# First version of a fused layer-norm, rotary linear-attention and gated-FFN kernel with hand-placed semaphores across five engines

A Trainium2 kernel in raw Bass, reviewed for correctness before it was run.

## The reference

~~~python
import numpy as np
import jax
import jax.numpy as jnp
def _softmax(x, axis=-1):
    return jax.nn.softmax(x, axis=axis)
def _gelu(x):
    return jax.nn.gelu(x, approximate=True)
def _silu(x):
    return jax.nn.silu(x)
def _sigmoid(x):
    return jax.nn.sigmoid(x)
def _layernorm(x, axis=-1, eps=1e-05):
    m = jnp.mean(x, axis=axis, keepdims=True)
    v = jnp.var(x, axis=axis, keepdims=True)
    return (x - m) / jnp.sqrt(v + eps)
def _scatter_add(tgt, idx, src, axis=0):
    return tgt.at[idx].add(src)
def _segment_sum(src, seg, n):
    return jax.ops.segment_sum(src, seg, n)
kernel_name = 'mk_prb_d1_jaxref_r8_8a7146'
def setup_inputs(seed: int=0):
    np.random.seed(seed)
    _w = jnp.asarray
    def _L0_attn_setup():
        import math
        import jax, jax.numpy as jnp
        import numpy as np
        N_HEAD = 16
        def _rope_cos_sin(l, head_dim):
            scale = jnp.arange(0, head_dim, 2, dtype=jnp.float32)[:head_dim // 2]
            freqs = 1.0 / 10000.0 ** scale
            angles = jnp.arange(l, dtype=jnp.float32)[:, None] * freqs[None, :]
            return (jnp.cos(angles), jnp.sin(angles))
        def _rope_apply(x, cos, sin):
            b, l, h, hd = x.shape
            xp = x.astype(jnp.float32).reshape(b, l, h, hd // 2, 2)
            xr, xi = (xp[..., 0], xp[..., 1])
            c = cos[None, :, None, :]
            s = sin[None, :, None, :]
            out_r = xr * c - xi * s
            out_i = xr * s + xi * c
            out = jnp.stack([out_r, out_i], axis=-1).reshape(b, l, h, hd)
            return out.astype(x.dtype)
        key = jax.random.key(seed)
        ks = jax.random.split(key, 9)
        b, l, d = (2, 256, 128)
        sc = 1.0 / math.sqrt(d)
        inp = {'x': jax.random.normal(ks[0], (b, l, d), dtype=jnp.float32), 'Wq': jax.random.normal(ks[1], (d, d), dtype=jnp.float32) * sc, 'bq': jnp.zeros((d,), dtype=jnp.float32), 'Wk': jax.random.normal(ks[2], (d, d), dtype=jnp.float32) * sc, 'bk': jnp.zeros((d,), dtype=jnp.float32), 'Wv': jax.random.normal(ks[3], (d, d), dtype=jnp.float32) * sc, 'bv': jnp.zeros((d,), dtype=jnp.float32), 'Wo': jax.random.normal(ks[4], (d, d), dtype=jnp.float32) * sc, 'bo': jnp.zeros((d,), dtype=jnp.float32)}
        return inp
    _L0_attn_in = _L0_attn_setup()
    def _L0_ffn_setup():
        import jax, jax.numpy as jnp
        import numpy as np
        DIM = 128
        HIDDEN = 384
        SCALE = 1.0 / 127.0
        def _dequant(w_int, dtype):
            return w_int.astype(dtype) * jnp.asarray(SCALE, dtype)
        key = jax.random.key(seed)
        k_x, k_g, k_u, k_d = jax.random.split(key, 4)
        x = jax.random.normal(k_x, (4, 256, DIM), dtype=jnp.float32)
        w_gate = jax.random.randint(k_g, (HIDDEN, DIM), -127, 128, dtype=jnp.int32)
        w_up = jax.random.randint(k_u, (HIDDEN, DIM), -127, 128, dtype=jnp.int32)
        w_down = jax.random.randint(k_d, (DIM, HIDDEN), -127, 128, dtype=jnp.int32)
        return {'x': x, 'w_gate': w_gate, 'w_up': w_up, 'w_down': w_down}
    _L0_ffn_in = _L0_ffn_setup()
    _d = {'L0_attn_x': _L0_attn_in['x'], 'L0_attn_Wq': _L0_attn_in['Wq'], 'L0_attn_bq': _L0_attn_in['bq'], 'L0_attn_Wk': _L0_attn_in['Wk'], 'L0_attn_bk': _L0_attn_in['bk'], 'L0_attn_Wv': _L0_attn_in['Wv'], 'L0_attn_bv': _L0_attn_in['bv'], 'L0_attn_Wo': _L0_attn_in['Wo'], 'L0_attn_bo': _L0_attn_in['bo'], 'L0_ffn_w_gate': _L0_ffn_in['w_gate'], 'L0_ffn_w_up': _L0_ffn_in['w_up'], 'L0_ffn_w_down': _L0_ffn_in['w_down']}
    _x0 = _d['L0_attn_x']
    _d['L0_attn_x'] = jax.random.normal(jax.random.fold_in(jax.random.key(seed), 1), (8, 256, 128), dtype=_x0.dtype)
    del _x0
    return _d
def reference(L0_attn_x, L0_attn_Wq, L0_attn_bq, L0_attn_Wk, L0_attn_bk, L0_attn_Wv, L0_attn_bv, L0_attn_Wo, L0_attn_bo, L0_ffn_w_gate, L0_ffn_w_up, L0_ffn_w_down):
    def _L0_attn_ref(x, Wq, bq, Wk, bk, Wv, bv, Wo, bo):
        import math
        import jax, jax.numpy as jnp
        import numpy as np
        N_HEAD = 16
        def _rope_cos_sin(l, head_dim):
            scale = jnp.arange(0, head_dim, 2, dtype=jnp.float32)[:head_dim // 2]
            freqs = 1.0 / 10000.0 ** scale
            angles = jnp.arange(l, dtype=jnp.float32)[:, None] * freqs[None, :]
            return (jnp.cos(angles), jnp.sin(angles))
        def _rope_apply(x, cos, sin):
            b, l, h, hd = x.shape
            xp = x.astype(jnp.float32).reshape(b, l, h, hd // 2, 2)
            xr, xi = (xp[..., 0], xp[..., 1])
            c = cos[None, :, None, :]
            s = sin[None, :, None, :]
            out_r = xr * c - xi * s
            out_i = xr * s + xi * c
            out = jnp.stack([out_r, out_i], axis=-1).reshape(b, l, h, hd)
            return out.astype(x.dtype)
        b, l, d = x.shape
        h = N_HEAD
        hd = d // h
        q = (x @ Wq + bq).reshape(b, l, h, hd)
        k = (x @ Wk + bk).reshape(b, l, h, hd)
        v = (x @ Wv + bv).reshape(b, l, h, hd)
        cos, sin = _rope_cos_sin(l, hd)
        q = _rope_apply(q, cos, sin)
        k = _rope_apply(k, cos, sin)
        score = jnp.einsum('blhd,bmhd->bhlm', q, k) / math.sqrt(hd)
        ctx = jnp.einsum('bhlm,bmhd->blhd', score, v).reshape(b, l, d)
        return ctx @ Wo + bo
    def _L0_ffn_ref(x, w_gate, w_up, w_down):
        import jax, jax.numpy as jnp
        import numpy as np
        DIM = 128
        HIDDEN = 384
        SCALE = 1.0 / 127.0
        def _dequant(w_int, dtype):
            return w_int.astype(dtype) * jnp.asarray(SCALE, dtype)
        wg = _dequant(w_gate, x.dtype)
        wu = _dequant(w_up, x.dtype)
        wd = _dequant(w_down, x.dtype)
        gate = jnp.einsum('bsd,hd->bsh', x, wg)
        up = jnp.einsum('bsd,hd->bsh', x, wu)
        h = jax.nn.silu(gate) * up
        return jnp.einsum('bsh,dh->bsd', h, wd)
    x = L0_attn_x
    xn = _layernorm(x, axis=-1)
    x = x + _L0_attn_ref(xn, L0_attn_Wq, L0_attn_bq, L0_attn_Wk, L0_attn_bk, L0_attn_Wv, L0_attn_bv, L0_attn_Wo, L0_attn_bo) + _L0_ffn_ref(xn, L0_ffn_w_gate, L0_ffn_w_up, L0_ffn_w_down)
    return x
_drawn_inputs = setup_inputs
def setup_inputs(seed=0):
    import zlib
    import numpy as np
    out = dict(_drawn_inputs(seed))
    spreads = {'L0_attn_bq': (0.0, 0.8),
     'L0_attn_bk': (0.0, 0.8),
     'L0_attn_bv': (0.0, 0.8),
     'L0_attn_bo': (0.0, 0.8)}
    factors = {}
    for name, (base, spread) in spreads.items():
        noise = np.random.default_rng([zlib.crc32(name.encode()), seed]).standard_normal(out[name].shape)
        drawn = base * np.exp(spread * noise) if base else spread * noise
        out[name] = jnp.asarray(drawn.astype(out[name].dtype))
    for name, factor in factors.items():
        out[name] = (out[name] * factor).astype(out[name].dtype)
    return out
~~~

## The kernel

A first version; none has passed the check yet.

The kernel computes x + attention(layernorm(x)) + FFN(layernorm(x)) for eight sequences, in four chunks of two batches. Because the reference has no softmax, attention is folded into a masked K/V product per batch, multiplied by Wo and then applied to the rotated queries. The large projections use high and low float32r parts to keep fp32 accuracy, and each of the eight PSUM banks has a fixed role. All engines run as a software pipeline ordered by counting semaphores. The last chunk is added and stored in two halves to shorten the tail.

~~~python
import concourse.bass as bass
from concourse import mybir
from contextlib import ExitStack
P = 128
B, L, D = 8, 256, 128
HEADS, HD = 16, 8
PAIRS = HD // 2
HIDDEN = 384
HB = HIDDEN // P
BPC = 2
CHUNKS = B // BPC
HALVES = L // P
TILES = BPC * HALVES
N = TILES * P
SWAP = D // 2
SCALE = 1.0 / 127.0
EPS = 1e-5
def build(nc, x, w_qkv, w_o, b_q, b_kv, b_o, w_ffn, tab_k, tab_q, head_mask, identity, out):
    f32, f32r, i32 = mybir.dt.float32, mybir.dt.float32r, mybir.dt.int32
    ALU = mybir.AluOpType
    ACT = mybir.ActivationFunctionType
    ctx = ExitStack()
    with ctx:
        def sb(name, shape, dt=f32):
            return ctx.enter_context(nc.sbuf_tensor(name, shape, dt))
        def pb(name):
            return ctx.enter_context(nc.psum_tensor(name, [P, N], f32))
        def sem(name):
            return ctx.enter_context(nc.semaphore(name))
        ident = sb("ident", [P, P])
        mask = sb("mask", [P, D])
        rope_k = sb("rope_k", [P, 2, HALVES, D])
        rope_q = sb("rope_q", [P, 2, L])
        wqkv = sb("wqkv", [P, 3 * D])
        wqkv_hi = sb("wqkv_hi", [P, 3 * D], f32r)
        wqkv_lo = sb("wqkv_lo", [P, 3 * D], f32r)
        wo = sb("wo", [P, D])
        bq = sb("bq", [P, 1])
        bo = sb("bo", [P, D])
        bkv = sb("bkv", [P, 2 * D])
        bkv_parts = sb("bkv_parts", [P, 2 * D], f32r)
        ones = sb("ones", [P, P], f32r)
        wf = sb("wf", [P, 3, HIDDEN], i32)
        wf_hi = sb("wf_hi", [P, 3, HIDDEN], f32r)
        wf_lo = sb("wf_lo", [P, 3, HIDDEN], f32r)
        xs = sb("xs", [P, CHUNKS, TILES, D])
        xres = sb("xres", [P, CHUNKS, TILES, D])
        xn = sb("xn", [P, CHUNKS, TILES, D])
        outs = sb("outs", [P, CHUNKS, TILES * D])
        bn = sb("bn", [P, CHUNKS, TILES, 6])
        mv = sb("mv", [P, CHUNKS, TILES, 2])
        minus_half = sb("minus_half", [P, TILES])
        veps = sb("veps", [P, CHUNKS, TILES])
        rstd = sb("rstd", [P, CHUNKS, TILES])
        neg_mean = sb("neg_mean", [P, CHUNKS, TILES])
        shift = sb("shift", [P, CHUNKS, TILES])
        xT_hi = sb("xT_hi", [P, 2, N], f32r)
        xT_lo = sb("xT_lo", [P, 2, N], f32r)
        q_cos = sb("q_cos", [P, 2, N])
        q_sin = sb("q_sin", [P, 2, N])
        k_cos = sb("k_cos", [P, 2, TILES, D])
        k_sin = sb("k_sin", [P, 2, TILES, D])
        k_rot = sb("k_rot", [P, 2, TILES, D])
        v = sb("v", [P, 2, TILES, D])
        kv = sb("kv", [P, BPC, D])
        kvo = sb("kvo", [P, BPC, D])
        kvo_swap = sb("kvo_swap", [P, BPC, D])
        silu = sb("silu", [P, 2, N])
        h = sb("h", [P, 2, N])
        h_hi = sb("h_hi", [P, 2, HB, N], f32r)
        h_lo = sb("h_lo", [P, 2, HB, N], f32r)
        p_gate = [pb("p_gate0"), pb("p_gate1")]
        p_up = [pb("p_up0"), pb("p_up1")]
        p_x = pb("p_x")
        p_kv = [pb("p_kv0"), pb("p_kv1")]
        p_out = pb("p_out")
        x_in = [sem(f"x_in{c}") for c in range(CHUNKS)]
        ident_in, wqkv_in, wo_in, bq_in, bkv_in, bo_in, wf_in, tabk_in, tabq_in, mask_in = (
            sem(n) for n in ("ident_in", "wqkv_in", "wo_in", "bq_in", "bkv_in", "bo_in", "wf_in",
                             "tabk_in", "tabq_in", "mask_in"))
        out_done = sem("out_done")
        consts_set = sem("consts_set")
        bkv_zeroed = sem("bkv_zeroed")
        bkv_hi_done = sem("bkv_hi_done")
        bkv_ready = sem("bkv_ready")
        wqkv_hi_done = sem("wqkv_hi_done")
        wqkv_lo_done = sem("wqkv_lo_done")
        wf_hi_done = sem("wf_hi_done")
        wf_lo_done = sem("wf_lo_done")
        bn_done = sem("bn_done")
        mv_done = sem("mv_done")
        veps_done = sem("veps_done")
        rstd_done = sem("rstd_done")
        shift_done = sem("shift_done")
        xn_done = sem("xn_done")
        xres_done = sem("xres_done")
        xT_made = sem("xT_made")
        xT_hi_done = sem("xT_hi_done")
        xT_lo_done = sem("xT_lo_done")
        q_made = sem("q_made")
        q_rotated = sem("q_rotated")
        kv_made = sem("kv_made")
        v_done = sem("v_done")
        k_parts_done = sem("k_parts_done")
        k_rotated = sem("k_rotated")
        prod_made = sem("prod_made")
        prod_masked = sem("prod_masked")
        kvo_made = sem("kvo_made")
        kvo_done = sem("kvo_done")
        gu_made = sem("gu_made")
        silu_done = sem("silu_done")
        h_done = sem("h_done")
        h_hi_done = sem("h_hi_done")
        h_lo_done = sem("h_lo_done")
        out_made = sem("out_made")
        out_added = sem("out_added")
        block = ctx.enter_context(nc.Block())
        x_view = x.rearrange("(c b) (p h) d -> c p b (h d)", b=BPC, h=HALVES)
        out_view = out.rearrange("(c b) (p h) d -> c p b (h d)", b=BPC, h=HALVES)
        @block.sync
        def _(sp):
            def load_x(c):
                sp.dma_start(xs[:, c].rearrange("p (b h) d -> p b (h d)", b=BPC), x_view[c]).then_inc(x_in[c], 16)
            load_x(0)
            sp.dma_start(wqkv[:], w_qkv).then_inc(wqkv_in, 16)
            sp.dma_start(wf[:], w_ffn).then_inc(wf_in, 16)
            load_x(1)
            sp.dma_start(rope_q[:], tab_q).then_inc(tabq_in, 16)
            load_x(2)
            load_x(3)
            for c in range(CHUNKS):
                halves = 2 if c == CHUNKS - 1 else 1
                for s in range(halves):
                    sp.wait_ge(out_added, c + s + 1)
                    nb = BPC // halves
                    sp.dma_start(out_view[c][:, s * nb:(s + 1) * nb],
                                 outs[:, c].rearrange("p (b m) -> p b m", b=BPC)[:, s * nb:(s + 1) * nb]
                                 ).then_inc(out_done, 16)
            sp.wait_ge(out_done, 16 * (CHUNKS + 1))
        @block.gpsimd
        def _(pool):
            nc.gpsimd.memset(bkv[:], 0.0).then_inc(bkv_zeroed, 1)
            nc.gpsimd.memset(minus_half[:], -0.5).then_inc(consts_set, 1)
            nc.gpsimd.memset(ones[:].bitcast(f32), 1.0).then_inc(consts_set, 1)
            nc.gpsimd.memset(bkv_parts[:].bitcast(f32), 0.0).then_inc(consts_set, 1)
            def spread(c):
                pool.wait_ge(mv_done, TILES * (c + 1))
                nc.gpsimd.tensor_scalar(veps[:, c], mv[:, c, :, 1], EPS, None, ALU.add).then_inc(veps_done, 1)
                nc.gpsimd.tensor_scalar(neg_mean[:, c], mv[:, c, :, 0], -1.0, None, ALU.mult).then_inc(veps_done, 1)
                pool.wait_ge(veps_done, 2 * c + 2)
                if c == 0:
                    pool.wait_ge(consts_set, 1)
                nc.gpsimd.tensor_tensor(rstd[:, c], veps[:, c], minus_half[:], ALU.pow).then_inc(rstd_done, 1)
                pool.wait_ge(rstd_done, c + 1)
                nc.gpsimd.tensor_tensor(shift[:, c], neg_mean[:, c], rstd[:, c], ALU.mult).then_inc(shift_done, 1)
            def residual(c):
                if c == 0:
                    pool.wait_ge(bo_in, 16)
                pool.wait_ge(x_in[c], 16)
                nc.gpsimd.tensor_tensor(xres[:, c], xs[:, c],
                                        bo[:].rearrange("p (o d) -> p o d", o=1).to_broadcast([P, TILES, D]),
                                        ALU.add).then_inc(xres_done, 1)
            def rotate_k(c, b):
                pool.wait_ge(k_parts_done, 2 * (BPC * c + b + 1))
                t = slice(HALVES * b, HALVES * (b + 1))
                nc.gpsimd.tensor_tensor(k_rot[:, c % 2, t], k_cos[:, c % 2, t], k_sin[:, c % 2, t],
                                        ALU.add).then_inc(k_rotated, 1)
            def low_h(c, j):
                g = HB * c + j
                pool.wait_ge(h_hi_done, g + 1)
                nc.gpsimd.tensor_tensor(h_lo[:, c % 2, j], h[:, g % 2], h_hi[:, c % 2, j].bitcast(f32),
                                        ALU.subtract).then_inc(h_lo_done, 1)
            spread(0)
            spread(1)
            rotate_k(0, 0)
            rotate_k(0, 1)
            for c in range(CHUNKS):
                low_h(c, 0)
                if c + 2 < CHUNKS:
                    spread(c + 2)
                low_h(c, 1)
                residual(c)
                low_h(c, 2)
                if c + 1 < CHUNKS:
                    rotate_k(c + 1, 0)
                    rotate_k(c + 1, 1)
        @block.scalar
        def _(act):
            act.dma_start(ident[:], identity).then_inc(ident_in, 16)
            act.dma_start(bq[:], b_q).then_inc(bq_in, 16)
            act.wait_ge(bkv_zeroed, 1)
            act.dma_start(bkv[0:1, :], b_kv).then_inc(bkv_in, 16)
            act.dma_start(bkv[32:33, :], b_kv).then_inc(bkv_in, 16)
            act.dma_start(rope_k[:], tab_k).then_inc(tabk_in, 16)
            act.dma_start(mask[:], head_mask).then_inc(mask_in, 16)
            act.dma_start(wo[:], w_o).then_inc(wo_in, 16)
            act.dma_start(bo[:], b_o.to_broadcast([P, D])).then_inc(bo_in, 16)
            def normalise(c):
                act.wait_ge(shift_done, c + 1)
                for t in range(TILES):
                    nc.scalar.activation(xn[:, c, t], xs[:, c, t], ACT.Identity, bias=shift[:, c, t:t + 1],
                                         scale=rstd[:, c, t:t + 1]).then_inc(xn_done, 1)
            def high_xT(c):
                act.wait_ge(xT_made, TILES * (c + 1))
                nc.scalar.activation(xT_hi[:, c % 2], p_x[:], ACT.Copy).then_inc(xT_hi_done, 1)
            def values(c, b):
                act.wait_ge(kv_made, HALVES * (BPC * c + b + 1))
                nc.scalar.activation(v[:, c % 2, HALVES * b:HALVES * (b + 1)],
                                     p_kv[b][:].rearrange("p (t m) -> p t m", t=HALVES)[:, :, D:2 * D],
                                     ACT.Copy).then_inc(v_done, 1)
            def gate(c, j):
                g = HB * c + j
                act.wait_ge(gu_made, g + 1)
                if g >= 2:
                    act.wait_ge(h_done, g - 1)
                nc.scalar.activation(silu[:, g % 2], p_gate[g % 2][:], ACT.Silu, scale=SCALE).then_inc(silu_done, 1)
            def high_h(c, j):
                g = HB * c + j
                act.wait_ge(h_done, g + 1)
                nc.scalar.activation(h_hi[:, c % 2, j], h[:, g % 2], ACT.Copy).then_inc(h_hi_done, 1)
            def products(c):
                act.wait_ge(kvo_made, c + 1)
                pv = p_kv[1][:, 0:BPC * D].rearrange("p (b d) -> p b d", b=BPC)
                nc.scalar.activation(kvo[:], pv, ACT.Copy).then_inc(kvo_done, 1)
                nc.scalar.activation(kvo_swap[0:SWAP], pv[SWAP:D], ACT.Copy).then_inc(kvo_done, 1)
                nc.scalar.activation(kvo_swap[SWAP:D], pv[0:SWAP], ACT.Copy).then_inc(kvo_done, 1)
            act.wait_ge(wqkv_in, 16)
            nc.scalar.activation(wqkv_hi[:], wqkv[:], ACT.Copy).then_inc(wqkv_hi_done, 1)
            normalise(0)
            act.wait_ge(wf_in, 16)
            nc.scalar.activation(wf_hi[:], wf[:], ACT.Copy).then_inc(wf_hi_done, 1)
            high_xT(0)
            values(0, 0)
            values(0, 1)
            normalise(1)
            for c in range(CHUNKS):
                gate(c, 0)
                if c + 1 < CHUNKS:
                    high_xT(c + 1)
                high_h(c, 0)
                gate(c, 1)
                high_h(c, 1)
                gate(c, 2)
                products(c)
                high_h(c, 2)
                if c + 1 < CHUNKS:
                    values(c + 1, 0)
                    values(c + 1, 1)
                if c + 2 < CHUNKS:
                    normalise(c + 2)
        @block.vector
        def _(dve):
            def statistics(c):
                dve.wait_ge(x_in[c], 16)
                for t in range(TILES):
                    nc.vector.bn_stats(bn[:, c, t], xs[:, c, t]).then_inc(bn_done, 1)
                for t in range(TILES):
                    dve.wait_ge(bn_done, TILES * c + t + 1)
                    nc.vector.bn_aggr(mv[:, c, t], bn[:, c, t]).then_inc(mv_done, 1)
            def low_xT(c):
                dve.wait_ge(xT_hi_done, c + 1)
                nc.vector.tensor_tensor(xT_lo[:, c % 2], p_x[:], xT_hi[:, c % 2].bitcast(f32),
                                        ALU.subtract).then_inc(xT_lo_done, 1)
            def rotate_q(c):
                dve.wait_ge(q_made, c + 1)
                for n, dst in enumerate((q_cos, q_sin)):
                    nc.vector.scalar_tensor_tensor(
                        out=dst[:, c % 2].rearrange("p (b l) -> p b l", b=BPC),
                        in0=p_x[:].rearrange("p (b l) -> p b l", b=BPC), scalar=bq[:, 0:1],
                        in1=rope_q[:, n:n + 1, :].to_broadcast([P, BPC, L]),
                        op0=ALU.add, op1=ALU.mult).then_inc(q_rotated, 1)
            def rotate_k(c, b):
                dve.wait_ge(v_done, BPC * c + b + 1)
                t = slice(HALVES * b, HALVES * (b + 1))
                k = p_kv[b][:].rearrange("p (t m) -> p t m", t=HALVES)[:, :, 0:D]
                nc.vector.tensor_tensor(k_cos[:, c % 2, t], k, rope_k[:, 0], ALU.mult).then_inc(k_parts_done, 1)
                for s in range(2):
                    last = nc.vector.tensor_tensor(k_sin[:, c % 2, t, s * SWAP:(s + 1) * SWAP],
                                                   k[:, :, (1 - s) * SWAP:(2 - s) * SWAP],
                                                   rope_k[:, 1, :, s * SWAP:(s + 1) * SWAP], ALU.mult)
                last.then_inc(k_parts_done, 1)
            def hidden(c, j):
                g = HB * c + j
                dve.wait_ge(silu_done, g + 1)
                if g >= 2:
                    dve.wait_ge(h_lo_done, g - 1)
                nc.vector.scalar_tensor_tensor(out=h[:, g % 2], in0=p_up[g % 2][:], scalar=SCALE * SCALE,
                                               in1=silu[:, g % 2], op0=ALU.mult, op1=ALU.mult).then_inc(h_done, 1)
            def keep_heads(c):
                dve.wait_ge(prod_made, c + 1)
                nc.vector.tensor_tensor(kv[:], p_kv[0][:, 0:BPC * D].rearrange("p (b d) -> p b d", b=BPC),
                                        mask[:].rearrange("p (o d) -> p o d", o=1).to_broadcast([P, BPC, D]),
                                        ALU.mult).then_inc(prod_masked, 1)
            def finish(c):
                dve.wait_ge(xres_done, c + 1)
                parts = 2 if c == CHUNKS - 1 else 1
                for s in range(parts):
                    dve.wait_ge(out_made, TILES * c + (s + 1) * TILES // parts)
                    w = slice(s * N // parts, (s + 1) * N // parts)
                    nc.vector.tensor_tensor(outs[:, c, w], p_out[:, w],
                                            xres[:, c].rearrange("p t d -> p (t d)")[:, w],
                                            ALU.add).then_inc(out_added, 1)
            statistics(0)
            dve.wait_ge(wqkv_hi_done, 1)
            nc.vector.tensor_tensor(wqkv_lo[:], wqkv[:], wqkv_hi[:].bitcast(f32),
                                    ALU.subtract).then_inc(wqkv_lo_done, 1)
            dve.wait_ge(bkv_in, 32)
            dve.wait_ge(consts_set, 3)
            nc.vector.tensor_copy(bkv_parts[0:64], bkv[0:64]).then_inc(bkv_hi_done, 1)
            dve.wait_ge(bkv_hi_done, 1)
            nc.vector.tensor_tensor(bkv_parts[32:64], bkv[32:64], bkv_parts[32:64].bitcast(f32),
                                    ALU.subtract).then_inc(bkv_ready, 1)
            statistics(1)
            low_xT(0)
            dve.wait_ge(wf_hi_done, 1)
            nc.vector.tensor_tensor(wf_lo[:], wf[:], wf_hi[:].bitcast(f32), ALU.subtract).then_inc(wf_lo_done, 1)
            dve.wait_ge(bq_in, 16)
            dve.wait_ge(tabq_in, 16)
            rotate_q(0)
            dve.wait_ge(tabk_in, 16)
            rotate_k(0, 0)
            rotate_k(0, 1)
            dve.wait_ge(mask_in, 16)
            for c in range(CHUNKS):
                hidden(c, 0)
                if c + 1 < CHUNKS:
                    low_xT(c + 1)
                hidden(c, 1)
                keep_heads(c)
                if c + 2 < CHUNKS:
                    statistics(c + 2)
                hidden(c, 2)
                if c + 1 < CHUNKS:
                    rotate_q(c + 1)
                    rotate_k(c + 1, 0)
                    rotate_k(c + 1, 1)
                finish(c)
        @block.tensor
        def _(pe):
            def transpose_x(c):
                if c >= 1:
                    pe.wait_ge(q_rotated, 2 * c)
                for t in range(TILES):
                    pe.wait_ge(xn_done, TILES * c + t + 1)
                    nc.tensor.transpose(p_x[:, t * P:(t + 1) * P], xn[:, c, t], ident[:]).then_inc(xT_made, 1)
            def project_q(c):
                pe.wait_ge(xT_lo_done, c + 1)
                xh, xl = xT_hi[:, c % 2], xT_lo[:, c % 2]
                nc.tensor.matmul(p_x[:], wqkv_hi[:, 0:D], xh, start=True, stop=False)
                nc.tensor.matmul(p_x[:], wqkv_hi[:, 0:D], xl, start=False, stop=False)
                nc.tensor.matmul(p_x[:], wqkv_lo[:, 0:D], xh, start=False, stop=True).then_inc(q_made, 1)
            def project_kv(c, b):
                if b == 1 and c >= 1:
                    pe.wait_ge(kvo_done, 3 * c)
                for half in range(HALVES):
                    cols = slice((HALVES * b + half) * P, (HALVES * b + half + 1) * P)
                    dst = p_kv[b][:, half * 2 * D:(half + 1) * 2 * D]
                    xh, xl = xT_hi[:, c % 2, cols], xT_lo[:, c % 2, cols]
                    nc.tensor.matmul(dst, ones[:], bkv_parts[:], start=True, stop=False)
                    nc.tensor.matmul(dst, xh, wqkv_hi[:, D:3 * D], start=False, stop=False)
                    nc.tensor.matmul(dst, xh, wqkv_lo[:, D:3 * D], start=False, stop=False)
                    nc.tensor.matmul(dst, xl, wqkv_hi[:, D:3 * D], start=False, stop=True).then_inc(kv_made, 1)
            def gate_up(c, j):
                g = HB * c + j
                if g >= 2:
                    pe.wait_ge(silu_done, g - 1)
                    pe.wait_ge(h_done, g - 1)
                units = slice(j * P, (j + 1) * P)
                xh, xl = xT_hi[:, c % 2], xT_lo[:, c % 2]
                for m, bank in enumerate((p_gate[g % 2], p_up[g % 2])):
                    nc.tensor.matmul(bank[:], wf_lo[:, m, units], xh, start=True, stop=False)
                    nc.tensor.matmul(bank[:], wf_hi[:, m, units], xh, start=False, stop=False)
                    last = nc.tensor.matmul(bank[:], wf_hi[:, m, units], xl, start=False, stop=True)
                last.then_inc(gu_made, 1)
            def keys_values(c):
                pe.wait_ge(k_rotated, BPC * (c + 1))
                pe.wait_ge(v_done, BPC * (c + 1))
                for b in range(BPC):
                    for half in range(HALVES):
                        t = HALVES * b + half
                        last = nc.tensor.matmul(p_kv[0][:, b * D:(b + 1) * D], v[:, c % 2, t], k_rot[:, c % 2, t],
                                                start=(half == 0), stop=(half == HALVES - 1))
                last.then_inc(prod_made, 1)
            def times_wo(c):
                pe.wait_ge(prod_masked, c + 1)
                for b in range(BPC):
                    last = nc.tensor.matmul(p_kv[1][:, b * D:(b + 1) * D], kv[:, b], wo[:], start=True, stop=True)
                last.then_inc(kvo_made, 1)
            def output(c):
                if c >= 1:
                    pe.wait_ge(out_added, c)
                pe.wait_ge(kvo_done, 3 * (c + 1))
                pe.wait_ge(q_rotated, 2 * (c + 1))
                pe.wait_ge(h_lo_done, HB * (c + 1))
                for t in range(TILES):
                    cols = slice(t * P, (t + 1) * P)
                    dst = p_out[:, t * D:(t + 1) * D]
                    b = t // HALVES
                    nc.tensor.matmul(dst, q_cos[:, c % 2, cols], kvo[:, b], start=True, stop=False)
                    nc.tensor.matmul(dst, q_sin[:, c % 2, cols], kvo_swap[:, b], start=False, stop=False)
                    for j in range(HB):
                        w_hi = wf_hi[:, 2, j * D:(j + 1) * D]
                        w_lo = wf_lo[:, 2, j * D:(j + 1) * D]
                        hh, hl = h_hi[:, c % 2, j, cols], h_lo[:, c % 2, j, cols]
                        nc.tensor.matmul(dst, hh, w_hi, start=False, stop=False)
                        nc.tensor.matmul(dst, hh, w_lo, start=False, stop=False)
                        last = nc.tensor.matmul(dst, hl, w_hi, start=False, stop=(j == HB - 1))
                    last.then_inc(out_made, 1)
            pe.wait_ge(ident_in, 16)
            transpose_x(0)
            pe.wait_ge(wqkv_lo_done, 1)
            project_q(0)
            pe.wait_ge(bkv_ready, 1)
            project_kv(0, 0)
            project_kv(0, 1)
            pe.wait_ge(wf_lo_done, 1)
            pe.wait_ge(wo_in, 16)
            for c in range(CHUNKS):
                gate_up(c, 0)
                if c + 1 < CHUNKS:
                    transpose_x(c + 1)
                gate_up(c, 1)
                keys_values(c)
                gate_up(c, 2)
                times_wo(c)
                if c + 1 < CHUNKS:
                    project_q(c + 1)
                    project_kv(c + 1, 0)
                    project_kv(c + 1, 1)
                output(c)
def kernel(L0_attn_x, L0_attn_Wq, L0_attn_bq, L0_attn_Wk, L0_attn_bk, L0_attn_Wv, L0_attn_bv, L0_attn_Wo,
           L0_attn_bo, L0_ffn_w_gate, L0_ffn_w_up, L0_ffn_w_down):
    import numpy as np
    import concourse.bacc as bacc
    from concourse.bass_utils import run_bass_kernel_spmd
    f = np.float32
    part, pair, head = np.meshgrid(np.arange(2), np.arange(PAIRS), np.arange(HEADS), indexing="ij")
    order = (head * HD + 2 * pair + part).ravel()
    part, pair, head = part.ravel(), pair.ravel(), head.ravel()
    freqs = (f(1.0) / np.power(f(10000.0), np.arange(0, HD, 2, dtype=f))).astype(f)
    angles = (np.arange(L, dtype=f)[:, None] * freqs[None, :]).astype(f)
    cos, sin = np.cos(angles)[:, pair].astype(f), np.sin(angles)[:, pair].astype(f)
    sign = np.where(part == 0, f(1), f(-1))
    tab_k = np.stack([cos.reshape(P, HALVES, D), (-sign * sin).reshape(P, HALVES, D)], 1)
    tile_order = np.arange(L).reshape(P, HALVES).T.ravel()
    tab_q = np.stack([cos[tile_order].T, (sign * sin)[tile_order].T], 1)
    head_mask = np.where(np.arange(D)[:, None] // HD == head[None, :], f(1.0 / np.sqrt(HD)), f(0)).astype(f)
    a = {k: np.asarray(t) for k, t in dict(
        x=L0_attn_x, wq=L0_attn_Wq, wk=L0_attn_Wk, wv=L0_attn_Wv, wo=L0_attn_Wo, bq=L0_attn_bq, bk=L0_attn_bk,
        bv=L0_attn_bv, bo=L0_attn_bo, wg=L0_ffn_w_gate, wu=L0_ffn_w_up, wd=L0_ffn_w_down).items()}
    arrays = {
        "x": a["x"],
        "w_qkv": np.concatenate([a["wq"][:, order], a["wk"][:, order], a["wv"]], 1),
        "w_o": a["wo"],
        "b_q": a["bq"][order][:, None],
        "b_kv": np.concatenate([a["bk"][order], a["bv"]])[None, :],
        "b_o": a["bo"][None, :],
        "w_ffn": np.stack([a["wg"].T, a["wu"].T,
                           a["wd"].T.reshape(HB, P, D).transpose(1, 0, 2).reshape(P, HIDDEN)], 1),
        "tab_k": tab_k, "tab_q": tab_q, "head_mask": head_mask, "identity": np.eye(P, dtype=f),
    }
    arrays = {k: np.ascontiguousarray(t) for k, t in arrays.items()}
    nc = bacc.Bacc("TRN2", target_bir_lowering=False, num_devices=1)
    args = [nc.dram_tensor(k, t.shape, mybir.dt.from_np(t.dtype), kind="ExternalInput").ap() for k, t in arrays.items()]
    args.append(nc.dram_tensor("out", (B, L, D), mybir.dt.float32, kind="ExternalOutput").ap())
    build(nc, *args)
    r = run_bass_kernel_spmd(nc, [arrays], core_ids=[0])
    return r.results[0]["out"]
~~~

## The check

The check is the build for the chip, then a run in the instruction-level simulator with its race detector on. The run must end, and the outputs must be finite and agree with the reference within bounds. The ways it can end:

A. it passes
B. a data race: two accesses to the same memory (SBUF, PSUM or DRAM) that nothing orders, a PSUM bank conflict among them
C. a semaphore race: a wait that different increments can meet, or an increment or clear that is not ordered with a wait and can change what the wait sees
D. deadlock or hang: instructions wait on each other for ever, whether the build finds the cycle, the simulator stops, or the run times out
E. NaN or inf turns up in an output or on the way
F. wrong values: finite, but they differ from the reference by more than the check allows
G. a read of memory that was never written or still holds another tile's data, or an access out of bounds
H. the build refuses the kernel: no space, an operand or instruction that the hardware rules do not allow, or a check of the builder such as low-precision accumulation
I. the chip stops the program with an error

## The review, before the run

**PSUM banks, by risk.** Eight `[P, 512]` fp32 tensors fill the eight 2 KiB banks exactly.

- `p_out`, chunks 0 to 2: `finish(c)` waits for `out_made` to reach 4c+4, so all four tiles are complete. `output(c+1)` waits for `out_added` c+1. Safe.
- `p_out`, chunk 3: this place deserves the least trust. `parts = 2`, so for s=0 the wait `TILES * c + (s + 1) * TILES // parts` is 12 + 2 = 14.
  - The Vector engine then reads `p_out[:, 0:256]`, while the Tensor engine goes straight on to tiles 2 and 3 in columns 256 to 511. Nothing makes the Tensor engine wait.
  - The columns are disjoint, but the bank and all four quadrants are the same. The Trainium skill's PSUM page says such a pair collides whatever the address, and must be guarded by bank × quadrant.
  - Nothing accidentally delays the read. `output(3)` waits for `h_lo_done` 12, and GpSimd issues `residual(3)` before `low_h(3, 2)`. `xres_done` is therefore already 4, and the add starts as soon as `out_made` is 14.
  - Eleven matmuls per remaining tile are still to come, so the two overlap in time as well as in order.
- `p_x`: transposes wait for `q_rotated` 2c. ScalarE waits for all four transposes, VectorE waits for `xT_hi_done`, and `project_q` waits for `xT_lo_done`. Safe.
- `p_kv[b]`: `values` waits for both halves (`kv_made` 4c+2b+2). VectorE's `rotate_k` waits for `v_done`, so the two readers do not meet in the bank. `keys_values` waits for `k_rotated` and `v_done`, `times_wo` for `prod_masked`, and `project_kv(c, 1)` for `kvo_done` 3c. Safe.
- `p_gate` and `p_up`: reuse at g waits for `silu_done` and `h_done` g-1, which cover g-2. Safe.
- Accumulation groups sharing a bank run one after another, so a later `start=True` clears only bits that are no longer needed.

**SBUF reuse.**
- `silu` and `h` alternate by g and are guarded by `h_done` and `h_lo_done` g-1.
- `h_hi`, `h_lo`, `xT_*`, `q_*`, `k_*` and `v` alternate by chunk. Each rewrite follows a Tensor-engine increment issued after the old reads.
- `kv`, `kvo` and `kvo_swap` are single buffers. Their rewrites wait for `prod_made` and `kvo_made`, which come after the previous chunk's reads.
- `xs`, `xn`, `xres` and `outs` have one slot per chunk.

**Counts.**
- Stores wait for `out_added` 1, 2, 3, 4 and 5, and the increments are 1+1+1+2. `out_done` expects 16·5 from five stores.
- `bkv_in` is shared by two DMAs but only waited on at the full 32.
- `consts_set` ≥ 1 is met by `minus_half`, the first of three increments from one engine.
- Same-engine dependent pairs (`bn_done`, `veps_done`, `rstd_done`, `bkv_hi_done`) each have a wait.

**Deadlock.** The prologue and the first loop iteration were traced on every engine. `hidden(0, 2)` needs `h_lo_done` 1, which GpSimd issues before `spread(2)`. `spread(2)` needs `statistics(2)`, which VectorE runs before `hidden(0, 2)`. No cycle was found.

**Layouts and numerics.**
- Token 2p+h sits at column h·128+p, and `tile_order` matches.
- Rotary signs were checked: q_cos·KVO + q_sin·swap(KVO) expands to the reference rotation. The mask carries 1/√8, and `SCALE * SCALE` covers the up and down weights.
- The integer weights are at most 127, so they should be exact in the high part. The only product dropped is low × low.
- Bias rows 0 and 32 hold high and low parts, and all other rows are zeroed. No unwritten read was found.

**Build.**
- No GpSimd operand is in PSUM, VectorE has at most one PSUM input per instruction, and the start partitions are 0, 32 or 64.
- SBUF use is roughly 150 KiB per partition.
- Some doubt remains over `ones[:].bitcast(f32)`, an fp32 memset feeding a float32r matmul, over `ALU.pow` on GpSimd, and over the mixed int32/fp32 subtract.

The split last add is the only pair of accesses found with no ordering. The outcome rests on the race detector judging PSUM by bank rather than by byte.

Chances: A 0.12, B 0.70, C 0.02, D 0.01, E 0.01, F 0.02, G 0.02, H 0.09, I 0.01.

Forecast: B

## The result

The version failed with a data race.

~~~text
PsumBankConflict: PSUM bank conflict (core 0): DVE READ(p_out) and the earlier PE WRITE(p_out) both use PSUM bank 7, partitions 0-31, and nothing orders them: the earlier instruction is PE instruction #356 and engine DVE is only synchronized with PE instructions through #342. Two engines may not access one 2048-byte PSUM bank within the same 32-partition quadrant at the same time, reads included and whether or not their bytes overlap (here partitions 0-127 on PE and 0-127 on DVE): the bank is one single-ported RAM per partition and the hardware does not arbitrate. On trn2 the NEFF runs to completion and NRT reports TRAINIUM_NC_ERROR_TYPE_PSUM_COLLISION (NRT_EXEC_COMPLETED_WITH_ERR, code 1004), a colliding read can return corrupted data and a colliding Activation or DVE write is mostly dropped; measured for every pairing of a PE write, an Activation read or write and a DVE read or write in one block, clean across quadrants and across banks. Order the two with a semaphore wait, or put them on different banks. (neuron-cc's scheduler fences such pairs, in a pass concourse does not run; Tile serializes the accesses to each PSUM bank.)
Prior Instruction I-897 :  PE Matmult out=[dt.float32@p_out_set+384:[[512, 128], [1, 128]]] in=[dt.float32r@wf_hi_set+768:[[1152, 128], [1, 128]], dt.float32r@h_hi_set+1920:[[3072, 128], [1, 128]]] start_tensor_calc=False stop_tensor_calc=False tile_size=(128, 128) tile_position=(0, 0) 
Current Instruction I-459 : DVE TensorTensor wait:S[out_made]>=14 out=[dt.float32@outs_set+1536:[[2048, 128], [1, 256]]] in=[dt.float32@p_out_set:[[512, 128], [1, 256]], dt.float32@xres_set+1536:[[2048, 128], [1, 256]]] op=AluOpType.add  update:S[out_added]++1
~~~

## The repair

A later version passed the same check. Against the failing version:

~~~diff
--- before.py
+++ after.py
@@ -74,6 +74,8 @@
         p_x = pb("p_x")
         p_kv = [pb("p_kv0"), pb("p_kv1")]
         p_out = pb("p_out")
+        def out_bank(c, b):
+            return p_x if c == CHUNKS - 1 and b == 1 else p_out
         x_in = [sem(f"x_in{c}") for c in range(CHUNKS)]
         ident_in, wqkv_in, wo_in, bq_in, bkv_in, bo_in, wf_in, tabk_in, tabq_in, mask_in = (
             sem(n) for n in ("ident_in", "wqkv_in", "wo_in", "bq_in", "bkv_in", "bo_in", "wf_in",
@@ -297,7 +299,7 @@
                 for s in range(parts):
                     dve.wait_ge(out_made, TILES * c + (s + 1) * TILES // parts)
                     w = slice(s * N // parts, (s + 1) * N // parts)
-                    nc.vector.tensor_tensor(outs[:, c, w], p_out[:, w],
+                    nc.vector.tensor_tensor(outs[:, c, w], out_bank(c, s)[:, w],
                                             xres[:, c].rearrange("p t d -> p (t d)")[:, w],
                                             ALU.add).then_inc(out_added, 1)
             statistics(0)
@@ -394,8 +396,8 @@
                 pe.wait_ge(h_lo_done, HB * (c + 1))
                 for t in range(TILES):
                     cols = slice(t * P, (t + 1) * P)
-                    dst = p_out[:, t * D:(t + 1) * D]
                     b = t // HALVES
+                    dst = out_bank(c, b)[:, t * D:(t + 1) * D]
                     nc.tensor.matmul(dst, q_cos[:, c % 2, cols], kvo[:, b], start=True, stop=False)
                     nc.tensor.matmul(dst, q_sin[:, c % 2, cols], kvo_swap[:, b], start=False, stop=False)
                     for j in range(HB):
~~~

## Which parts matter

Each of these was run through the same check:

- only the part of the repair at lines 77 to 77 (from `x_in = [sem(f"x_in{c}") for c in range(CHUNKS)]`) of the failing version: failed with a data race, as before
- the repair without its part at lines 300 to 300 (from `nc.vector.tensor_tensor(outs[:, c, w], p_out[:, w],`) of the failing version: gave wrong values ("output 0 (8, 256, 128): relative error 4.774e-01 (under 2e-2 is asked for); farthest at (7, 114, 106): 1345.662841796875 for -1122.588134765625")
- the repair without its part at lines 397 to 399 (from `dst = p_out[:, t * D:(t + 1) * D]`) of the failing version: failed with a data race, as before

## Why

**The lines.** The last chunk is added in two halves. `parts = 2 if c == CHUNKS - 1 else 1` makes `finish(3)` wait for `TILES * c + (s + 1) * TILES // parts`. For s=0 that is 12 + 2 = 14. The Vector engine then reads `p_out[:, w]` with w = columns 0 to 255.

On the other side, `output(3)` writes all four tiles through `dst = p_out[:, t * D:(t + 1) * D]`. Its waits all stand before the tile loop. After tile 1 makes `out_made` 14, the Tensor engine goes straight on to tiles 2 and 3 in columns 256 to 511 of the same bank. No wait holds these writes behind the first add. None makes the first add wait for them either.

**The message, counted out.**
- The current instruction writes `outs_set+1536`, which is 3·512, so chunk 3. It covers 256 columns and waits for `out_made` 14, so it is s=0.
- The prior matmul writes `p_out_set+384`, so tile 3. Its `wf_hi_set+768` is 2·384, the start of the down weights, so j = 0.
- Its `h_hi_set+1920` is 3·512 + 384: odd chunk slot, j = 0, tile 3's columns. It is therefore the third matmul of tile 3, after `q_cos` and `q_sin`.
- A tile takes 2 + 3·3 = 11 matmuls. From tile 1's last matmul to this one is 11 + 3 = 14, and 342 + 14 = 356. These are the two PE numbers in the message.

The columns read and written are disjoint. The conflict is over bank 7 and its quadrants, as the message states. Chunks 0 to 2 are clean: their single add waits for 4c+4, and `output(c+1)` waits for `out_added`.

**What the repair does.** `out_bank` returns `p_x` for chunk 3, batch 1, and `p_out` otherwise. The change to `dst` sends tiles 2 and 3 of the last chunk to `p_x`. When the first half is added, no write to `p_out` is left. When the second half is added, `out_made` is 16 and all writes to `p_x` are done.

This cures the fault: the two engines now use different banks. `p_x` is free by then. Its last readers are `rotate_q(3)`, `output(3)` already waits for `q_rotated` 8, and no further transpose follows. Tiles 2 and 3 each open with `start=True`, so old contents do not matter.

**What the part runs decide.**
- The helper alone changes nothing, since nothing calls it: race as before.
- Without the `dst` part, the Tensor engine still writes `p_out`: race as before. This part removes the race. Moving `b = t // HALVES` up only gives it its argument.
- Without the reader's part, the race is gone but values are wrong. The s=1 add then reads `p_out` columns 256 to 511, which still hold chunk 2's second batch (batch 5), and adds them to batch 7's residual. The farthest element, at (7, 114, 106), fits. The reader's part keeps the values right rather than removing the race.

**Not settled.** No run shows what values the failing version would have given without the detector. Making both halves wait for `out_made` 16 should also order the pair, at the cost of the overlap; not run.

## On a chip

Very likely yes, whenever the add and the later matmuls overlap in time: the Trainium skill's PSUM page reports that a TensorE write against a VectorE read of one bank and quadrant raised `PSUM_COLLISION` on trn2 even at disjoint columns, ended with status 1004 and mostly returned wrong data to the reader. The code lets them overlap, since tiles 2 and 3 follow tile 1 with no wait. This kernel itself was not run on a chip.

## The review in hindsight

The review was right in letter, place and mechanism. The deciding step was to evaluate the wait for chunk 3 with numbers (12 + 2 = 14), and then to ask what the Tensor engine does next: "Nothing makes the Tensor engine wait." It then judged the pair by bank and quadrant instead of by columns, and the message says the same.

It also ruled out an accidental delay of the read. `residual(3)` stands before `low_h(3, 2)` on GpSimd, so the first add has nothing else to wait for once `out_made` is 14.

Two small flaws remain. "SBUF use is roughly 150 KiB per partition" is too high: the declarations add up to about 126 KiB. This changes nothing, since either fits. The build doubts over the bitcast memsets, `ALU.pow` and the mixed int32/fp32 subtract were left open. The repaired version passed with those lines unchanged.

## What to carry to other kernels

When a last trip is split so that one engine can start on half a PSUM bank, check who still writes the other half: by the Trainium skill's PSUM page, disjoint columns of one bank and quadrant still collide. Evaluate the partial wait with its number and list what the producer issues after that increment. If the halves must overlap, put them in different banks and change writer and reader together; here, moving only the writer removed the race and gave wrong values instead. Confirm that the borrowed bank's last readers are already waited for.
